# A change to a kernel

A Trainium2 kernel in raw Bass. Each change is traced through the code before it is run; then its result is given, and at the end why.

## The inputs

The reference program's inputs, by name, type and shape:

~~~text
x: float32 [1354, 256]
adj: float32 [1354, 1354]
L0_gnn_Wq: float32 [256, 256]
L0_gnn_bq: float32 [256]
L0_gnn_Wk: float32 [256, 256]
L0_gnn_bk: float32 [256]
L0_gnn_Wv: float32 [256, 256]
L0_gnn_bv: float32 [256]
L1_gnn_W_sa: float32 [256, 256]
L1_gnn_a_sa: float32 [1, 512]
L1_gnn_W_gcnb: float32 [256, 256]
L1_gnn_b_gcnb: float32 [256]
L1_gnn_Wa: float32 [1, 512]
L1_gnn_ba: float32 [1]
L1_gnn_Wb: float32 [1, 512]
L1_gnn_bb: float32 [1]
L2_gnn_W: float32 [256, 256]
L2_gnn_b: float32 [256]
L3_gnn_W: float32 [256, 256]
L3_gnn_U: float32 [256, 256]
~~~

## The kernel

This version passes the check below. Parts that the changes do not touch are left out, as marked.

~~~python
from contextlib import ExitStack
import concourse.bass as bass
from concourse import mybir
ALU = mybir.AluOpType
ACT = mybir.ActivationFunctionType
AX_X = mybir.AxisListType.X
F32 = mybir.dt.float32
F32R = mybir.dt.float32r
BF16 = mybir.dt.bfloat16
P = 128
N = 1354
D = 256
C = D // P
NB = -(-N // P)
LAST = N - (NB - 1) * P
W = D + 2
WA = D + 4
BANK = 512
PER = BANK // P
NG = -(-NB // PER)
NT = NG * NB
CW = [min(BANK, N - g * BANK) for g in range(NG)]
# ... lines 23 to 25 left out
RING = 3
# ... lines 27 to 32 left out
def rows(b):
    return LAST if b == NB - 1 else P
def blocks(g):
    return range(g * PER, min((g + 1) * PER, NB))
def last_of(g):
    return blocks(g)[-1] + 1
# ... lines 39 to 42 left out
        self.scores, self.shifts, self.moved, self.values, self.sums = scores, shifts, moved, values, sums
B0 = Banks([0, 1], [2, 3], [3, 7], [6, 5], [4, 5, 6, 7])
B3 = Banks([4, 5], [6, 7], [6, 7], [1, 2], [0, 1, 2, 3])
TURNED = [[2, 4, 1, 0] + [2, 4] * 3 + [2], [3, 3, 7, 3, 7, 3, 7, 3, 3, 3, 3], [7, 3] * 4 + [7, 6, 7], [3, 4] * 4 + [3, 0, 3]]
XB_BANKS, XA_BANKS = [4, 5, 6, 7], [0, 1, 2, 3]
# ... lines 48 to 53 left out
def graph_layers_kernel(nc, x, adjT, wq, wk, wvT, wsa, wgcn, w2, w3, w3T, u3T, asa, cols, rws, eye, out):
    with ExitStack() as ctx:
        def sb(name, shape, dt=F32, home=ctx):
            return home.enter_context(nc.sbuf_tensor(name, shape, dt))
        def sem(name):
            return ctx.enter_context(nc.semaphore(name))
        def sems(name, n):
            return [sem(f"{name}{k}") for k in range(n)]
        def f(ap):
            return ap.bitcast(F32)
        x_sb = sb("x_sb", [P, NB, D])
        adjT_sb = sb("adjT_sb", [P, NB, N])
# ... lines 66 to 83 left out
        wb_hi, wb_lo = sb("wb_hi", [P, C, W], F32R), sb("wb_lo", [P, C, W], F32R)
        raw_a, raw_b = sb("raw_a", [P, C, WA]), sb("raw_b", [P, C, W])
        gram = sb("gram", [P, C, D])
        w3T_sb, u3T_sb = sb("w3T_sb", [P, C, D]), sb("u3T_sb", [P, C, D])
        rows_sb = sb("rows_sb", [P, 3 * D + 2])
# ... lines 89 to 98 left out
        r_all = sb("r_all", [P, NG * PER])
        mx = sb("mx", [P, 2, PER])
        mxr = sb("mxr", [P, 2, PER])
# ... lines 102 to 108 stand in the diff
        rs1 = sb("rs1", [P, NB])
        rsi = sb("rsi", [P, NB])
        sal = sb("sal", [P, NB])
        deg = sb("deg", [P, NB])
        rdeg = sb("rdeg", [P, NB])
        hT = [t[:, 0:C * N].rearrange("p (c n) -> p c n", c=C) for t in (big_hi, big_lo)]
        g = [t[:, :].rearrange("p (b w) -> p b w", w=W) for t in (big_hi, big_lo)]
        tT = [t[:, 0:C * N].rearrange("p (c n) -> p c n", c=C) for t in (mid_hi, mid_lo)]
        hb = [t[:, :].rearrange("p (b c n) -> p b c n", c=C, n=P) for t in (mid_hi, mid_lo)]
        at = [t[:, 0:RING * BANK].rearrange("p (r n) -> p r n", r=RING) for t in (mid_hi, mid_lo)]
        def staged(k):
            return s_sb[:, k, :].rearrange("p (c n) -> p c n", c=C)
        wq_sb, wk_sb = staged(11), staged(12)
        bq_rep = s_sb[:, 14, 0:C * P].rearrange("p (c n) -> p c n", c=C)
# ... lines 123 to 129 stand in the diff
        def slot3(n):
            k = n % SLOTS3
            return (s_sb[:, k, :] if k < SLOTS else more[:, k - SLOTS, :])[0:rows(n % NB), 0:CW[n // NB]]
        def sum1(n):
            return s_sb[0:rows(n % NB), 9 + n % 6, 0:CW[n // NB]]
        def ring(t, n):
            return t[0:rows(n % NB), n % RING, 0:CW[n // NB]]
# ... lines 137 to 142 stand in the diff
            if layer in (0, 3):
                return [t[:, :, b * P:b * P + rows(b)] for t in hT]
            return [t[:, b, :, 0:rows(b)] for t in hb]
        ps = ctx.enter_context(nc.psum_tensor("ps", [P, 8, BANK], F32))
# ... lines 147 to 150 left out
        cols_in, ident_in, w_in, wv_in, lw_in, row_in = (sem(n) for n in ("cols_in", "ident_in", "w_in", "wv_in", "lw_in",
                                                                          "row_in"))
        wsa_in, wg_in, w2_in, w3_in, asa_in = (sem(n) for n in ("wsa_in", "wg_in", "w2_in", "w3_in", "asa_in"))
        x_in, a_in = sems("x_in", NG), sems("a_in", 6)
        out_sent, pads_set, consts_set, prep_v = sem("out_sent"), sem("pads_set"), sem("consts_set"), sem("prep_v")
        gq_mm, rcol_mm, bcol_mm, uw_mm, gram_mm = (sem(n) for n in ("gq_mm", "rcol_mm", "bcol_mm", "uw_mm", "gram_mm"))
        rcol_set, bqk_set, uw_set, gram_set, wlr_set, wext_set = (
            sem(n) for n in ("rcol_set", "bqk_set", "uw_set", "gram_set", "wlr_set", "wext_set"))
        whi, wlo = sems("whi", 7), sems("wlo", 7)
        st, mv, veps, rstd, ln = (sem(n) for n in ("st", "mv", "veps", "rstd", "ln"))
        zd, zt, hhi, hlo = (sem(n) for n in ("zd", "zt", "hhi", "hlo"))
        x_add = sems("x_add", 4)
        t_mm, t_hi, t_lo = sems("t_mm", 2), sems("t_hi", 2), sems("t_lo", 2)
        v_mm, vhi, vlo = sems("v_mm", 2), sems("vhi", 2), sem("vlo")
        s_mm, s_add, s_max, s_sub = sems("s_mm", 2), sems("s_add", 2), sems("s_max", 2), sems("s_sub", 2)
        mt_mm, mx_red, mx_sum, mx_set, mb_mm = (sems("mt_mm", 2), sems("mx_red", 2), sem("mx_sum"), sems("mx_set", 2),
                                                sems("mb_mm", 2))
        phi, pf, plo, agg = sem("phi"), sems("pf", 2), sem("plo"), sems("agg", 2)
        bv_add, rinv_set = sem("bv_add"), sems("rinv_set", 2)
        idle_set = sem("idle_set")
# ... lines 171 to 177 stand in the diff
        zz_set, zz_max, t2_set, ez_set, al_set, ral_set, t2_scaled = (
            sem(n) for n in ("zz_set", "zz_max", "t2_set", "ez_set", "al_set", "ral_set", "t2_scaled"))
        rs_set, rsi_set, sal_set, joined, th_set = (sem(n) for n in ("rs_set", "rsi_set", "sal_set", "joined", "th_set"))
        p2_mm, biased, h2hi, h2lo, mask2, agg2 = (sem(n) for n in ("p2_mm", "biased", "h2hi", "h2lo", "mask2", "agg2"))
        eye_add, w_set, tot_add, tot_mm = sem("eye_add"), sem("w_set"), sem("tot_add"), sem("tot_mm")
        def wait(eng, s, value):
            if value > 0:
                eng.wait_ge(s, value)
# ... lines 186 to 191 left out
        def _(sp):
            def weight(dst, src, signal):
                sp.dma_start(dst, src.rearrange("(c p) n -> p c n", p=P)).then_inc(signal, 16)
            def x_part(b0, b1, signal):
                sp.dma_start(x_sb[:, b0:b1, :],
                             x[b0 * P:b1 * P, :].rearrange("(b p) d -> p b d", p=P)).then_inc(signal, 16)
            def adj_part(gi, j0, j1, signal):
                at_ = slice(gi * BANK, gi * BANK + CW[gi])
                sp.dma_start(adjT_sb[:, j0:j1, at_], adjT[:, j0:j1, at_]).then_inc(signal, 16)
# ... lines 201 to 209 left out
            sp.dma_start(x_sb[0:LAST, NB - 1, :], x[(NB - 1) * P:N, :]).then_inc(x_in[2], 16)
# ... lines 211 to 214 left out
            sp.dma_start(rows_sb[:, :], rws.partition_broadcast(P)).then_inc(row_in, 16)
# ... lines 216 to 227 left out
            for b in range(NB):
                sp.wait_ge(x_add[3], b + 1)
# ... lines 230 to 232 left out
        def _(pool):
# ... lines 234 to 237 left out
            def norm(layer, gi):
                b0, b1 = blocks(gi)[0], last_of(gi)
                pool.wait_ge(veps, NG * layer + gi + 1)
                pool.tensor_tensor(mr_all[:, b0:b1, 1], mr_all[:, b0:b1, 1], mhalf[:, 0:1].broadcast_to((P, b1 - b0)),
                                   ALU.pow).then_inc(rstd, 1)
                pool.wait_ge(rstd, NG * layer + gi + 1)
                pool.tensor_tensor(mr_all[:, b0:b1, 0], mr_all[:, b0:b1, 0], mr_all[:, b0:b1, 1],
                                   ALU.mult).then_inc(ln, 1)
            def add_bv(b):
                pool.wait_ge(zd, b + 1)
                pool.tensor_tensor(x_sb[0:rows(b), b, :], x_sb[0:rows(b), b, :], bv_row[0:rows(b), :],
                                   ALU.add).then_inc(bv_add, 1)
            for gi in range(NG):
                norm(0, gi)
            pool.wait_ge(row_in, 16)
            pool.tensor_scalar(bv_row, bv_row, 0.5, None, ALU.add).then_inc(half_add, 1)
            pool.wait_ge(half_add, 1)
            for b in range(NB):
                add_bv(b)
            norm(1, 0)
            norm(1, 1)
            def sides(gi):
# ... lines 260 to 273 stand in the diff
            adj_lo(1)
            adj_lo(3)
            adj_lo(5)
            adj_lo(7)
            sides(2)
            for k in range(LEAD, NT + LEAD):
                if k + 1 < NT and (k + 1) % 2:
# ... lines 281 to 285 left out
            def values2_lo(b):
                pool.wait_ge(h2hi, b + 1)
                pool.tensor_tensor(v_lo[0:rows(b), b, 0:D], vb[0:rows(b), b % 4, :], f(v_hi[0:rows(b), b, 0:D]),
                                   ALU.subtract).then_inc(h2lo, 1)
            def plus_eye(b):
                r, n = rows(b), (b // PER) * NB + b
                pool.wait_ge(mask2, n + 1)
                pool.tensor_tensor(adjT_sb[0:r, b, b * P:b * P + r], adjT_sb[0:r, b, b * P:b * P + r], ident[0:r, 0:r],
                                   ALU.add).then_inc(eye_add, 1)
# ... lines 295 to 308 left out
            def add_total(n):
                gi, j = n // NB, n % NB
                pool.wait_ge(w_set, n + 1)
                if j:
                    wait(pool, tot_add, 10 * gi + j - 1)
                    r = total[0:rows(j), gi % 2, 0:CW[gi]]
                    pool.tensor_tensor(r, r, slot3(n), ALU.add).then_inc(tot_add, 1)
# ... lines 316 to 318 left out
        def _(act):
            def split(k, dst, src, scale=1.0):
                act.activation(dst, src, ACT.Copy, scale=scale).then_inc(whi[k], 1)
            def z(b, layer):
                act.wait_ge(ln, NG * layer + b // PER + 1)
                wait(act, zt, NB * layer + b - 3)
                act.activation(z_buf[:, b % 4, :], x_sb[:, b, :], ACT.Identity, bias=mr_all[:, b, 0:1],
                               scale=mr_all[:, b, 1:2]).then_inc(zd, 1)
            def h_hi(b, layer):
                act.wait_ge(zt, NB * layer + b + 1)
                if layer == 1 and b == 0:
                    act.wait_ge(s_mm[0], NT)
                if layer == 2 and b == 0:
                    act.wait_ge(xb_mm, NT)
                act.activation(h_block(b, layer)[0], turned(b, layer)[:, :, 0:rows(b)], ACT.Relu).then_inc(hhi, 1)
            def t_hi_part(gi, a):
                for m, bank in enumerate((B3 if a else B0).moved):
                    dst = tT[0][:, m, gi * BANK:gi * BANK + CW[gi]]
                    act.wait_ge(t_mm[a], 2 * gi + m + 1)
                    if a:
                        act.activation(dst, ps[:, bank, 0:CW[gi]], ACT.Copy, scale=TINY).then_inc(t_hi[a], 1)
                    else:
                        act.activation(dst, ps[:, bank, 0:CW[gi]], ACT.Identity, bias=bqk[:, m:m + 1]).then_inc(t_hi[a], 1)
            def values(b, a):
# ... lines 343 to 345 left out
                act.activation(dst, ps[0:rows(b), bank, 0:D], ACT.Copy).then_inc(vhi[a], 1)
            def exps(n):
                act.wait_ge(s_sub[0], n + 1)
                wait(act, agg[0], n - 2)
                act.activation(ring(p_hi, n), slot(n), ACT.Exp, scale=2.0).then_inc(phi, 1)
                act.activation(slot(n), slot(n), ACT.Exp, scale=2.0).then_inc(pf[0], 1)
            def nonzero(k):
                wait(act, nz_sum, k)
                if k == 0:
                    act.wait_ge(wext_set, 1)
                    for part in a_in:
                        act.wait_ge(part, 16)
                act.activation(nz[0:rows(k), 0:N], adjT_sb[0:rows(k), k, :], ACT.Sign).then_inc(nz_set, 1)
            def degree(k):
                u = nz[0:rows(k), 0:N]
                act.wait_ge(nz_set, k + 1)
# ... lines 362 to 369 stand in the diff
                act.activation(sx[0:rows(b), b, :], ps[0:rows(b), bank, D:WA], ACT.Copy).then_inc(sx_set, 1)
                act.wait_ge(agg[0], 2 * NB + b + 1)
                act.activation(v_hi[0:rows(b), b, 0:D], ps[0:rows(b), bank, 0:D], ACT.Copy).then_inc(h1hi, 1)
            def lay_left(gi):
                act.wait_ge(left_mm, gi + 1)
                act.wait_ge(plo, 2 * SLOTS + gi + 1)
                bank = item_bank("left", gi)
                act.activation(left[:, gi, 0:CW[gi]], ps[:, bank, 0:CW[gi]], ACT.Copy).then_inc(left_set, 1)
                b0, b1 = blocks(gi)[0], last_of(gi)
                act.wait_ge(sx_set, b1)
                act.activation(e_left[:, b0:b1], sx[:, b0:b1, 1], ACT.Exp, scale=SLOPE).then_inc(el_set, 1)
# ... lines 381 to 398 left out
                    t_hi_part(1, 0)
                if s == 9:
                    t_hi_part(2, 0)
# ... lines 402 to 408 stand in the diff
                        nonzero((s - 13) // 2)
                if s == 14:
                    act.wait_ge(wext_set, 1)
                    act.wait_ge(wsa_in, 16)
                    act.wait_ge(t_mm[0], 2 * NG)
# ... lines 414 to 418 left out
                    split(3, wb_hi[:, :, :], raw_b[:, :, :])
                if 33 <= s < 37:
# ... lines 421 to 426 stand in the diff
                    z(s - 36, 1)
                    h1_hi(s - 40)
# ... lines 429 to 433 left out
                    lay_left(0)
            def adj_hi(n):
# ... lines 436 to 442 stand in the diff
                j = n % NB
                act.wait_ge(right_set, j // PER + 1)
# ... lines 445 to 450 stand in the diff
                act.activation(ez[:, b0:b1, :], zz[:, b0:b1, :], ACT.Exp, scale=-1.0).then_inc(ez_set, 1)
            def scale_b(gi):
                act.wait_ge(ral_set, gi + 1)
                for b in blocks(gi):
                    u, r = t2[0:rows(b), gi % 2, b % PER, :], rows(b)
                    act.wait_ge(t2_set, b + 1)
                    act.activation(u, u, ACT.Copy, scale=ral[0:r, b, 1:2]).then_inc(t2_scaled, 1)
            def tanh(gi):
                for b in blocks(gi):
                    u = t2[0:rows(b), gi % 2, b % PER, :]
# ... lines 461 to 490 left out
            lay_left(2)
            adj_hi(8)
# ... lines 493 to 498 stand in the diff
                    exp1(m + 2)
                for gi in range(NG):
                    if k == NB * gi + 12:
                        gates_exp(gi)
                    if k == NB * gi + 14:
# ... lines 504 to 509 stand in the diff
                    split(4, wa_hi[:, :, 0:D], raw_a[:, :, 0:D])
                if 27 <= k < 31:
# ... lines 512 to 516 left out
                if k == 36:
                    act.wait_ge(uw_mm, 1)
                    act.activation(gram[:, :, :], ps[:, 4, :].rearrange("p (c n) -> p c n", c=C),
                                   ACT.Copy).then_inc(uw_set, 1)
                if k == 39:
                    act.wait_ge(gram_mm, 1)
                    act.activation(gram[:, :, :], ps[:, 5, :].rearrange("p (c n) -> p c n", c=C),
                                   ACT.Copy).then_inc(gram_set, 1)
            def values2(b):
                act.wait_ge(biased, b + 1)
                act.wait_ge(xa_mm, NT)
                act.activation(v_hi[0:rows(b), b, 0:D], vb[0:rows(b), b % 4, :], ACT.Copy).then_inc(h2hi, 1)
# ... lines 529 to 588 left out
        def _(dve):
# ... lines 590 to 614 left out
            def t_lo_part(gi, a):
                for m, bank in enumerate((B3 if a else B0).moved):
# ... lines 617 to 622 left out
                    else:
                        dve.scalar_tensor_tensor(out=tT[1][:, m, at_], in0=ps[:, bank, 0:CW[gi]], scalar=bqk[:, m:m + 1],
                                                 in1=f(tT[0][:, m, at_]), op0=ALU.add, op1=ALU.subtract).then_inc(
                                                     t_lo[a], 1)
            def values_lo(b):
# ... lines 628 to 630 left out
                dve.tensor_tensor(v_lo[0:r, b, 0:D], ps[0:r, bank, 0:D], f(v_hi[0:r, b, 0:D]), ALU.subtract).then_inc(vlo, 1)
            def add(n):
                gi, j = n // NB, n % NB
                dve.wait_ge(a_in[(0 if j < 3 else 1 if j < 6 else 2 if j < 9 else 3) if gi == 0 else 3 + gi], 16)
                dve.wait_ge(s_mm[0], n + 1)
                wait(dve, plo, n - SLOTS + 1)
                if n == 11:
                    dve.wait_ge(bcol_mm, 1)
                dve.tensor_tensor(slot(n), ps[0:rows(j), B0.scores[n % 2], 0:CW[gi]], adj_tile(n),
                                  ALU.add).then_inc(s_add[0], 1)
            def top(gi, a, op):
# ... lines 642 to 647 left out
                if a == 0:
                    r = r_all[:, gi * PER:gi * PER + k]
                    dve.wait_ge(mx_red[0], gi + 1)
                    dve.tensor_tensor(mxr[:, gi % 2, 0:k], mxr[:, gi % 2, 0:k], r, ALU.add).then_inc(mx_sum, 1)
                    dve.wait_ge(mx_sum, gi + 1)
                    dve.tensor_tensor(mx[:, gi % 2, 0:k], mxr[:, gi % 2, 0:k], r, ALU.subtract).then_inc(mx_set[0], 1)
            def running(n, a, op):
# ... lines 655 to 658 left out
                m, mine = m_sb[0:rows(j), gi % 2, 0:CW[gi]], slot3 if a else slot
                if j == 1:
                    wait(dve, mt_mm[a], gi - 1)
# ... lines 662 to 665 left out
            def shift(n, a):
                gi, j = n // NB, n % NB
                bank, mine = (B3 if a else B0).shifts[gi % 2], slot3 if a else slot
                dve.wait_ge(mb_mm[a], gi + 1)
                dve.wait_ge(s_max[a], 10 * (gi + 1))
                dve.tensor_tensor(mine(n), mine(n), ps[0:rows(j), bank, 0:CW[gi]], ALU.subtract).then_inc(s_sub[a], 1)
            def weights_lo(n):
                dve.wait_ge(pf[0], n + 1)
                wait(dve, agg[0], n - 2)
                dve.tensor_tensor(ring(p_lo, n), slot(n), f(ring(p_hi, n)), ALU.subtract).then_inc(plo, 1)
# ... lines 676 to 693 stand in the diff
                dve.tensor_tensor(v_lo[0:r, b, 0:D], ps[0:r, bank, 0:D], f(v_hi[0:r, b, 0:D]),
                                  ALU.subtract).then_inc(h1lo, 1)
            dve.memset(m_sb[:, :, :], 0.0).then_inc(idle_set, 1)
            dve.memset(f(v_hi[:, :, D:D + 1]), 1.0)
            dve.memset(f(v_hi[:, :, D + 1:W]), 0.0)
            dve.memset(f(v_lo[:, :, D:W]), 0.0)
            dve.memset(raw_b[:, :, D + 1:W], 0.0)
            dve.memset(ones[:, :], 1.0)
            dve.memset(deg[:, :], 1.0)
            dve.memset(r_all[:, :], 0.0)
            dve.memset(sx[:, :, :], 0.0)
            dve.memset(zz[:, :, :], 0.0)
            dve.memset(rs1[:, :], 1.0)
            dve.wait_ge(cols_in, 16)
            for c in range(C):
                dve.tensor_copy(bq_rep[:, c, :], bq_col[:, c:c + 1].broadcast_to((P, P)))
            dve.tensor_copy(raw_a[:, :, D + 2:D + 3], cols_sb[:, 3, :].unsqueeze(2))
            dve.tensor_copy(raw_a[:, :, D + 3:WA], cols_sb[:, 5, :].unsqueeze(2)).then_inc(prep_v, 1)
            def first_stats(gi):
                dve.wait_ge(x_in[gi], 32 if gi == NG - 1 else 16)
# ... lines 714 to 719 left out
            for b in range(4):
                dve.tensor_scalar(z_buf[:, b, :], x_sb[:, b, :], mr_all[:, b, 1:2], mr_all[:, b, 0:1], ALU.mult,
                                  ALU.add).then_inc(zd, 1)
# ... lines 723 to 737 left out
            def weights1():
# ... lines 739 to 741 left out
                for c in range(C):
                    for s in range(2):
                        wait(dve, wlr_set, 2 * c + s)
# ... lines 745 to 760 left out
            def weights1_b():
                dve.wait_ge(wlo[1], 1)
                dve.tensor_copy(raw_b[:, :, D:D + 1], cols_sb[:, 2, :].unsqueeze(2))
                dve.tensor_copy(raw_b[:, :, D + 1:W], cols_sb[:, 4, :].unsqueeze(2)).then_inc(wext_set, 1)
            for s in range(NB, NT + LAG - 1):
# ... lines 766 to 793 left out
                if s == 38:
                    stats(7, 1)
                    for b in range(4, 8):
# ... lines 797 to 802 stand in the diff
                    h1_lo(s - 40)
                if 42 <= s < 46:
# ... lines 805 to 817 stand in the diff
                    dve.wait_ge(plo, NT)
                dve.tensor_scalar(sum1(n), adj_tile(n), 0.0, FAR, ALU.is_equal, ALU.mult).then_inc(masked, 1)
            def ramp(n):
                gi, j = n // NB, n % NB
                dve.wait_ge(masked, n + 1)
                dve.wait_ge(left_set, gi + 1)
                dve.wait_ge(sx_set, j + 1)
                dve.scalar_tensor_tensor(out=sum1(n), in0=left[0:rows(j), gi, 0:CW[gi]], scalar=sx[0:rows(j), j, 0:1],
                                         in1=sum1(n), op0=ALU.add, op1=ALU.max).then_inc(ramp_done, 1)
            def e_lo_part(n):
                dve.wait_ge(e_f, n + 1)
# ... lines 829 to 845 stand in the diff
                dve.wait_ge(ez_set, gi + 1)
                dve.tensor_scalar(ez[:, b0:b1, :], ez[:, b0:b1, :], 1.0, None, ALU.add).then_inc(al_set, 1)
                dve.wait_ge(al_set, gi + 1)
                dve.reciprocal(ral[:, b0:b1, :], ez[:, b0:b1, :]).then_inc(ral_set, 1)
            def join(gi):
# ... lines 851 to 860 stand in the diff
                dve.tensor_tensor(sal[:, b0:b1], ral[:, b0:b1, 0], rsi[:, b0:b1], ALU.mult).then_inc(sal_set, 1)
                dve.wait_ge(sal_set, gi + 1)
                for b in blocks(gi):
                    r, bank, u = rows(b), XA_BANKS[b % PER], t2[0:rows(b), gi % 2, b % PER, :]
                    dve.wait_ge(t2_scaled, b + 1)
                    dve.scalar_tensor_tensor(out=u, in0=ps[0:r, bank, 0:D], scalar=sal[0:r, b:b + 1], in1=u, op0=ALU.mult,
                                             op1=ALU.add).then_inc(joined, 1)
            def add_gated(gi):
                for b in blocks(gi):
                    r = rows(b)
                    dve.wait_ge(th_set, b + 1)
                    dve.scalar_tensor_tensor(out=x_sb[0:r, b, :], in0=t2[0:r, gi % 2, b % PER, :], scalar=0.5,
                                             in1=x_sb[0:r, b, :], op0=ALU.mult, op1=ALU.add).then_inc(x_add[1], 1)
            h1_lo(4)
            add_out(2)
            for b in blocks(2):
                stats(b, 1)
            for b in blocks(2):
# ... lines 879 to 903 left out
            for k in range(LEAD, NT + LEAD):
                m = k - LEAD
                for gi in range(NG):
# ... lines 907 to 910 left out
                if m + 1 < NT:
                    e_lo_part(m + 1)
                if m + 3 < NT:
                    mask(m + 3)
                    ramp(m + 3)
                if k + 1 < NT and (k + 1) % 2 == 0:
                    adj_lo(k + 1)
                for gi in range(NG):
                    if k == NB * gi + 13:
                        gates(gi)
                    if gi < 2 and k == NB * gi + 21:
                        add_gated(gi)
# ... lines 923 to 928 stand in the diff
                    h_lo(k - 36, 2)
            def bias2(b):
                r, bank = rows(b), P2_BANKS[b % 2]
                dve.wait_ge(p2_mm, b + 1)
                wait(dve, h2lo, b - 3)
                dve.tensor_tensor(vb[0:r, b % 4, :], ps[0:r, bank, 0:D], b2_row[0:r, :], ALU.add).then_inc(biased, 1)
            def mask_2(n):
                wait(dve, agg2, n - 5)
                dve.wait_ge(xa_mm, NT)
                dve.tensor_scalar(mask_tile(n), adj_tile(n), 0.0, None, ALU.not_equal).then_inc(mask2, 1)
            def out2(gi):
                dve.wait_ge(agg2, NB * (gi + 1))
                for b in blocks(gi):
                    r, bank = rows(b), G2_BANKS[gi][b % PER]
                    dve.wait_ge(rdeg_set, 1)
                    dve.scalar_tensor_tensor(out=x_sb[0:r, b, :], in0=ps[0:r, bank, 0:D], scalar=rdeg[0:r, b:b + 1],
                                             in1=x_sb[0:r, b, :], op0=ALU.mult, op1=ALU.add).then_inc(x_add[2], 1)
# ... lines 946 to 1046 left out
        def _(pe):
# ... lines 1048 to 1071 left out
            def values(b, a):
# ... lines 1073 to 1075 left out
                if a:
                    wait(pe, vhi[1], b - 1)
                else:
                    wait(pe, vlo, b - 1)
                n = D if a else W
                project(ps[0:rows(b), bank, 0:n], b, layer, (wb_hi, wb_lo), n).then_inc(v_mm[a], 1)
            def make_t(gi, a):
                layer = 3 if a else 0
                pe.wait_ge(hlo, NB * layer + last_of(gi))
                for m, bank in enumerate((B3 if a else B0).moved):
                    wait(pe, t_lo[a], 2 * (gi - 1) + m + 1)
# ... lines 1087 to 1092 left out
            def score(n, a):
                gi, j = n // NB, n % NB
                banks, layer = (B3, 3) if a else (B0, 0)
                pe.wait_ge(t_lo[a], 2 * gi + 2)
                pe.wait_ge(hlo, NB * layer + (max(j + 1, 8) if a else j + 1))
                wait(pe, s_add[a], n - 1)
# ... lines 1099 to 1103 left out
                ins.then_inc(s_mm[a], 1)
            def turn_max(gi, a):
                bank = (B3 if a else B0).shifts[gi % 2]
                pe.wait_ge(s_max[a], 10 * (gi + 1))
                if gi == 2:
                    pe.wait_ge(s_sub[a], NB)
                    if a:
                        pe.wait_ge(rinv_set[1], PER)
                for b in blocks(gi):
# ... lines 1113 to 1115 left out
            def spread_max(gi, a):
                bank = (B3 if a else B0).shifts[gi % 2]
                pe.wait_ge(mx_set[a], gi + 1)
                for b in blocks(gi):
                    k = b % PER
# ... lines 1121 to 1129 stand in the diff
                    mine = slice((b % PER) * P, (b % PER) * P + rows(b))
                    out_ap = ps[0:rows(b), banks[b % PER], 0:cols_]
                    pe.matmul(out_ap, left_[0][0:k, n % RING, mine], right_[0][0:k, j, 0:cols_], start=(j == 0), stop=False)
                    pe.matmul(out_ap, left_[0][0:k, n % RING, mine], right_[1][0:k, j, 0:cols_], start=False, stop=False)
                before_lo()
                for b in blocks(gi):
                    mine = slice((b % PER) * P, (b % PER) * P + rows(b))
                    ins = pe.matmul(ps[0:rows(b), banks[b % PER], 0:cols_], left_[1][0:k, n % RING, mine],
                                    right_[0][0:k, j, 0:cols_], start=False, stop=(j == NB - 1))
                return ins
            def aggregate0(n):
                gi = n // NB
                pe.wait_ge(phi, n + 1)
                if n == 0:
                    pe.wait_ge(hlo, NB)
                    pe.wait_ge(vlo, NB)
                    pe.wait_ge(t_lo[0], 2 * NG)
                weighted(n, B0.sums, (p_hi, p_lo), (v_hi, v_lo), W, lambda: pe.wait_ge(plo, n + 1),
                         x_add[0]).then_inc(agg[0], 1)
# ... lines 1149 to 1184 left out
            def item(kind, b):
# ... lines 1186 to 1192 left out
                else:
# ... lines 1194 to 1196 left out
                    elif kind_ == "h":
                        pe.wait_ge(h1lo, b_ + 1)
                        pe.wait_ge(sx_set, b_ + 1)
                    else:
                        pe.wait_ge(left_set, b_ + 1)
                return bank
            def project_g(b):
# ... lines 1204 to 1206 left out
                project(ps[0:rows(b), bank, 0:W], b, 1, (wb_hi, wb_lo), W).then_inc(g_mm, 1)
# ... lines 1208 to 1212 left out
            def lay_left(gi):
                bank = item("left", gi)
                pe.wait_ge(sx_set, last_of(gi))
# ... lines 1216 to 1218 left out
                ins.then_inc(left_mm, 1)
            for s in range(NB, NT + LAG):
# ... lines 1221 to 1231 left out
                if s == 37:
                    pe.wait_ge(x_add[0], 2 * PER)
# ... lines 1234 to 1245 left out
                if 45 <= s:
                    project_h(s - 41)
            def aggregate_b(n):
# ... lines 1249 to 1259 stand in the diff
                pe.wait_ge(h1lo, n % NB + 1)
                if n == 0:
                    pe.wait_ge(left_set, NG)
                    pe.wait_ge(h1lo, NB)
                    pe.wait_ge(hlo, 2 * NB)
                weighted(n, XA_BANKS, (p_hi, p_lo), (v_hi, v_lo), W, lambda: pe.wait_ge(e_lo, n + 1),
# ... lines 1266 to 1268 left out
            aggregate_b(0)
            aggregate_b(1)
            turn(8, 1)
            aggregate_b(2)
            turn(9, 1)
            project_g(8)
            aggregate_b(3)
            turn(10, 1)
            project_g(9)
            aggregate_b(4)
            project_g(10)
            aggregate_b(5)
            project_h(8)
            project_h(9)
            aggregate_b(6)
            project_h(10)
# ... lines 1285 to 1293 stand in the diff
                    turn(0, 2)
                    turn(1, 2)
                if k == 37:
# ... lines 1297 to 1301 left out
                if k == 35:
                    pe.wait_ge(lw_in, 32)
                    pe.wait_ge(t2_set, NB)
# ... lines 1305 to 1308 left out
            def project2(b):
                pe.wait_ge(hlo, 2 * NB + b + 1)
                pe.wait_ge(wlo[4], 1)
                if b < 2:
                    pe.wait_ge(t2_set, NB)
# ... lines 1314 to 1317 left out
            def aggregate2(n):
# ... lines 1319 to 1327 left out
                if n == 2 * NB:
                    pe.wait_ge(x_add[2], PER)
# ... lines 1330 to 1364 left out
            def aggregate3(n):
# ... lines 1366 to 1371 left out
                if n % NB == 0:
                    wait(pe, x_add[3], last_of(gi - 1) if gi else 0)
# ... lines 1374 to 1386 left out
            for s in range(NT + LAG):
# ... lines 1388 to 1391 left out
                if s == 0:
                    pe.wait_ge(x_add[2], NB)
# ... lines 1394 to 1404 left out
                for gi in range(NG):
                    if s == NB * gi + 11:
                        if gi < 2:
                            pe.wait_ge(t_lo[1], 2 * NG)
# ... lines 1409 to 1413 left out
                for gi in range(NG):
# ... lines 1415 to 1417 left out
def kernel(**inputs):
    import numpy as _np
    import concourse.bacc as _bacc
    from concourse import mybir as _mybir
    from concourse.bass_utils import run_bass_kernel_spmd as _run
# ... lines 1423 to 1428 stand in the diff
        "wsa": a["L1_gnn_W_sa"], "wgcn": a["L1_gnn_W_gcnb"], "w2": a["L2_gnn_W"],
        "w3": a["L3_gnn_W"], "w3T": a["L3_gnn_W"].T, "u3T": a["L3_gnn_U"].T,
        "asa": a["L1_gnn_a_sa"].reshape(2, D),
# ... lines 1432 to 1442 left out
    args.append(nc.dram_tensor("out_dram", (N, D), _mybir.dt.float32, kind="ExternalOutput").ap())
# ... lines 1444 to 1446 left out
~~~

## The check

Each version is built for the chip and then run in the instruction-level simulator with its race detector on. The run must end, and the outputs must be finite and agree with the reference within bounds. A version can fail by a data race, a semaphore race, a deadlock, NaN or inf, wrong values, a read of memory that it has not written, or a refusal by the build. The simulator fills memory that was never written with NaN and refuses most reads of bytes that still belong to an earlier tile.

## Change 1, to the kernel above

~~~diff
--- before.py
+++ after.py
@@ -102,7 +102,6 @@
         rinv = sb("rinv", [P, NB])
         sx = sb("sx", [P, NB, 4])
         minus_r, e_left = sb("minus_r", [P, NB]), sb("e_left", [P, NB])
-        ext = sb("ext", [P, NB, 2])
         zz = sb("zz", [P, NB, 2])
         ez = sb("ez", [P, NB, 2])
         ral = sb("ral", [P, NB, 2])
@@ -123,7 +122,7 @@
         left = s_sb[:, 0:3, :]
         t2 = s_sb[:, 3:7, :].rearrange("p (u h) (b d) -> p u (h b) d", u=2, d=D)
         vb = m_sb[:, :, :].rearrange("p u (h d) -> p (u h) d", d=D)
-        bv_row, b2_row, bg_row, bab = rows_sb[:, 0:D], rows_sb[:, D:2 * D], rows_sb[:, 2 * D:3 * D], rows_sb[:, 3 * D:]
+        bv_row, b2_row, g_row = rows_sb[:, 0:D], rows_sb[:, D:2 * D], rows_sb[:, 2 * D:]
         bq_col, bk_col = cols_sb[:, 0, :], cols_sb[:, 1, :]
         def slot(n):
             return s_sb[0:rows(n % NB), n % SLOTS, 0:CW[n // NB]]
@@ -137,6 +136,13 @@
         def adj_tile(n):
             gi, j = n // NB, n % NB
             return adjT_sb[0:rows(j), j, gi * BANK:gi * BANK + CW[gi]]
+        def rows_b(j):
+            return rows(j) + (1 if j == NB - 1 else 0)
+        def adj_ring(t, n):
+            return t[0:rows_b(n % NB), n % RING, 0:CW[n // NB]]
+        def adj_tile_b(n):
+            gi, j = n // NB, n % NB
+            return adjT_sb[0:rows_b(j), j, gi * BANK:gi * BANK + CW[gi]]
         def mask_tile(n):
             return (p_hi if n % 6 < 3 else p_lo)[0:rows(n % NB), n % 3, 0:CW[n // NB]]
         def h_block(b, layer):
@@ -171,7 +177,7 @@
         nz_set, nz_sum, rdeg_set = sem("nz_set"), sem("nz_sum"), sem("rdeg_set")
         g_mm, ghi, glo, h_mm, h1hi, h1lo, sx_set = (
             sem(n) for n in ("g_mm", "ghi", "glo", "h_mm", "h1hi", "h1lo", "sx_set"))
-        left_mm, left_set, ext_set, half_add = sem("left_mm"), sem("left_set"), sem("ext_set"), sem("half_add")
+        left_mm, left_set, half_add, row_hi, row_lo = (sem(n) for n in ("left_mm", "left_set", "half_add", "row_hi", "row_lo"))
         right_set, el_set, el_eps = sem("right_set"), sem("el_set"), sem("el_eps")
         ahi, alo, alo_odd, xb_mm, xa_mm = sem("ahi"), sem("alo"), sem("alo_odd"), sem("xb_mm"), sem("xa_mm")
         masked, ramp_done, e_hi, e_f, e_lo = (sem(n) for n in ("masked", "ramp_done", "e_hi", "e_f", "e_lo"))
@@ -260,14 +266,12 @@
                 b0, b1 = blocks(gi)[0], last_of(gi)
                 pool.wait_ge(sx_set, b1)
                 pool.tensor_scalar(minus_r[:, b0:b1], sx[:, b0:b1, 0], -SLOPE, None, ALU.mult).then_inc(right_set, 1)
-                pool.tensor_tensor(ext[:, b0:b1, :], sx[:, b0:b1, 2:4], bab.unsqueeze(1).broadcast_to((P, b1 - b0, 2)),
-                                   ALU.add).then_inc(ext_set, 1)
                 pool.wait_ge(el_set, gi + 1)
                 pool.tensor_scalar(e_left[:, b0:b1], e_left[:, b0:b1], EPS, None, ALU.mult).then_inc(el_eps, 1)
             def adj_lo(n):
                 pool.wait_ge(ahi, n + 1)
                 wait(pool, xb_mm, n - 2)
-                pool.tensor_tensor(ring(at[1], n), adj_tile(n), f(ring(at[0], n)), ALU.subtract).then_inc(alo_odd, 1)
+                pool.tensor_tensor(adj_ring(at[1], n), adj_tile_b(n), f(adj_ring(at[0], n)), ALU.subtract).then_inc(alo_odd, 1)
             sides(0)
             norm(1, 2)
             sides(1)
@@ -362,8 +366,14 @@
                 act.activation(u, u, ACT.Square, accum_out=deg[0:rows(k), k:k + 1]).then_inc(nz_sum, 1)
             def g_hi(b):
                 act.wait_ge(g_mm, b + 1)
+                if b == NB - 1:
+                    act.wait_ge(row_lo, 1)
                 bank = item_bank("g", b)
                 act.activation(g[0][0:rows(b), b, :], ps[0:rows(b), bank, 0:W], ACT.Copy).then_inc(ghi, 1)
+            def g_row_hi():
+                act.wait_ge(row_in, 16)
+                act.wait_ge(s_mm[0], NT)
+                act.activation(g[0][64:LAST + 1, NB - 1, :], g_row[64:LAST + 1, :], ACT.Copy).then_inc(row_hi, 1)
             def h1_hi(b):
                 act.wait_ge(h_mm, b + 1)
                 bank = item_bank("h", b)
@@ -402,7 +412,7 @@
             for s in range(NB, NT + 13):
                 if s >= 13:
                     exps(s - 13)
-                if 13 <= s < 13 + 2 * NB:
+                if 13 <= s < 23:
                     if (s - 13) % 2:
                         degree((s - 13) // 2)
                     else:
@@ -421,6 +431,8 @@
                     z(s - 33, 1)
                 if 36 <= s < 40:
                     h_hi(s - 36, 1)
+                if s == 36:
+                    g_row_hi()
                 if 37 <= s < 41:
                     g_hi(s - 37)
                 if 40 <= s < 44:
@@ -436,7 +448,7 @@
                 wait(act, xb_mm, n - 2)
                 if n < RING:
                     act.wait_ge(h_mm, 2 * n + 2)
-                act.activation(ring(at[0], n), adj_tile(n), ACT.Copy).then_inc(ahi, 1)
+                act.activation(adj_ring(at[0], n), adj_tile_b(n), ACT.Copy).then_inc(ahi, 1)
             def exp1(n):
                 act.wait_ge(ramp_done, n + 1)
                 wait(act, xa_mm, n - 2)
@@ -445,6 +457,13 @@
                 bias = minus_r[0:rows(j), j:j + 1]
                 act.activation(ring(p_hi, n), sum1(n), ACT.Exp, bias=bias, scale=SLOPE - 1.0).then_inc(e_hi, 1)
                 act.activation(sum1(n), sum1(n), ACT.Exp, bias=bias, scale=SLOPE - 1.0).then_inc(e_f, 1)
+            def empty_b(gi):
+                act.wait_ge(xb_mm, NB * (gi + 1))
+                for b in blocks(gi):
+                    if gi == 2:
+                        act.wait_ge(x_add[1], b % PER + 1)
+                    act.activation(t2[0:rows(b), gi % 2, b % PER, :], ps[0:rows(b), XB_BANKS[b % PER], 0:D],
+                                   ACT.Copy).then_inc(t2_set, 1)
             def gates_exp(gi):
                 b0, b1 = blocks(gi)[0], last_of(gi)
                 act.wait_ge(zz_max, gi + 1)
@@ -493,6 +512,9 @@
             adj_hi(9)
             for k in range(LEAD, NT + LEAD):
                 m = k - LEAD
+                for gi in range(NG):
+                    if k == NB * gi + 11:
+                        empty_b(gi)
                 if k + 2 < NT:
                     adj_hi(k + 2)
                 if m + 2 < NT:
@@ -504,6 +526,11 @@
                         scale_b(gi)
                     if gi < 2 and k == NB * gi + 20:
                         tanh(gi)
+                if 10 <= k < 22:
+                    if k % 2:
+                        degree(k // 2)
+                    else:
+                        nonzero(k // 2)
                 if k == 16:
                     act.wait_ge(w2_in, 16)
                     act.wait_ge(h_mm, NB)
@@ -676,18 +703,22 @@
             def add_out(gi):
                 dve.wait_ge(agg[0], NB * (gi + 1))
                 dve.wait_ge(bv_add, NB)
+                b0, b1 = blocks(gi)[0], last_of(gi)
+                banks = slice(B0.sums[0], B0.sums[0] + b1 - b0)
+                dve.reciprocal(rinv[:, b0:b1], ps[:, banks, D]).then_inc(rinv_set[0], 1)
                 for b in blocks(gi):
                     r, bank = rows(b), B0.sums[b % PER]
-                    dve.reciprocal(rinv[0:r, b:b + 1], ps[0:r, bank, D:D + 1]).then_inc(rinv_set[0], 1)
-                for b in blocks(gi):
-                    r, bank = rows(b), B0.sums[b % PER]
-                    dve.wait_ge(rinv_set[0], b + 1)
+                    dve.wait_ge(rinv_set[0], gi + 1)
                     dve.scalar_tensor_tensor(out=x_sb[0:r, b, :], in0=ps[0:r, bank, 0:D], scalar=rinv[0:r, b:b + 1],
                                              in1=x_sb[0:r, b, :], op0=ALU.mult, op1=ALU.add).then_inc(x_add[0], 1)
             def g_lo(b):
                 r, bank = rows(b), item_bank("g", b)
                 dve.wait_ge(ghi, b + 1)
                 dve.tensor_tensor(g[1][0:r, b, :], ps[0:r, bank, 0:W], f(g[0][0:r, b, :]), ALU.subtract).then_inc(glo, 1)
+            def g_row_lo():
+                dve.wait_ge(row_hi, 1)
+                dve.tensor_tensor(g[1][64:LAST + 1, NB - 1, :], g_row[64:LAST + 1, :], f(g[0][64:LAST + 1, NB - 1, :]),
+                                  ALU.subtract).then_inc(row_lo, 1)
             def h1_lo(b):
                 r, bank = rows(b), item_bank("h", b)
                 dve.wait_ge(h1hi, b + 1)
@@ -797,6 +828,8 @@
                         aggr(b, 1)
                 if 36 <= s < 40:
                     h_lo(s - 36, 1)
+                if s == 37:
+                    g_row_lo()
                 if 37 <= s < 41:
                     g_lo(s - 37)
                 if 40 <= s < 44:
@@ -805,13 +838,10 @@
                     h_lo(s - 38, 1)
                 if 43 <= s < 47:
                     g_lo(s - 39)
-                if s == 45:
-                    dve.wait_ge(nz_sum, NB)
-                    dve.reciprocal(rdeg[:, :], deg[:, :]).then_inc(rdeg_set, 1)
             def adj_lo(n):
                 dve.wait_ge(ahi, n + 1)
                 wait(dve, xb_mm, n - 2)
-                dve.tensor_tensor(ring(at[1], n), adj_tile(n), f(ring(at[0], n)), ALU.subtract).then_inc(alo, 1)
+                dve.tensor_tensor(adj_ring(at[1], n), adj_tile_b(n), f(adj_ring(at[0], n)), ALU.subtract).then_inc(alo, 1)
             def mask(n):
                 wait(dve, e_lo, n - 5)
                 if n == 0:
@@ -829,17 +859,12 @@
                 wait(dve, xa_mm, n - 2)
                 dve.tensor_tensor(ring(p_lo, n), sum1(n), f(ring(p_hi, n)), ALU.subtract).then_inc(e_lo, 1)
             def sums_b(gi):
+                b0, b1 = blocks(gi)[0], last_of(gi)
+                banks = slice(XB_BANKS[0], XB_BANKS[0] + b1 - b0)
                 dve.wait_ge(xb_mm, NB * (gi + 1))
-                dve.wait_ge(ext_set, gi + 1)
-                for b in blocks(gi):
-                    r, bank = rows(b), XB_BANKS[b % PER]
-                    dve.tensor_tensor(zz[0:r, b, :], ps[0:r, bank, D:W], ext[0:r, b, :], ALU.add).then_inc(zz_set, 1)
-                    if gi == 2:
-                        dve.wait_ge(x_add[1], b % PER + 1)
-                    dve.tensor_tensor(t2[0:r, gi % 2, b % PER, :], ps[0:r, bank, 0:D], bg_row[0:r, :],
-                                      ALU.add).then_inc(t2_set, 1)
-                b0, b1 = blocks(gi)[0], last_of(gi)
-                dve.wait_ge(zz_set, b1)
+                dve.wait_ge(sx_set, b1)
+                dve.tensor_tensor(zz[:, b0:b1, :], ps[:, banks, D:W], sx[:, b0:b1, 2:4], ALU.add).then_inc(zz_set, 1)
+                dve.wait_ge(zz_set, gi + 1)
                 dve.tensor_scalar(zz[:, b0:b1, :], zz[:, b0:b1, :], -87.0, None, ALU.max).then_inc(zz_max, 1)
             def gates(gi):
                 b0, b1 = blocks(gi)[0], last_of(gi)
@@ -851,10 +876,9 @@
                 b0, b1 = blocks(gi)[0], last_of(gi)
                 dve.wait_ge(xa_mm, NB * (gi + 1))
                 dve.wait_ge(el_eps, gi + 1)
-                for b in blocks(gi):
-                    r, bank = rows(b), XA_BANKS[b % PER]
-                    dve.tensor_tensor(rs1[0:r, b:b + 1], ps[0:r, bank, D:D + 1], e_left[0:r, b:b + 1], ALU.add).then_inc(rs_set, 1)
-                dve.wait_ge(rs_set, b1)
+                banks = slice(XA_BANKS[0], XA_BANKS[0] + b1 - b0)
+                dve.tensor_tensor(rs1[:, b0:b1], ps[:, banks, D], e_left[:, b0:b1], ALU.add).then_inc(rs_set, 1)
+                dve.wait_ge(rs_set, gi + 1)
                 dve.reciprocal(rsi[:, b0:b1], rs1[:, b0:b1]).then_inc(rsi_set, 1)
                 dve.wait_ge(rsi_set, gi + 1)
                 dve.wait_ge(ral_set, gi + 1)
@@ -923,6 +947,9 @@
                     if gi < 2 and NB * gi + 22 <= k < NB * gi + 26:
                         stats(gi * PER + k - NB * gi - 22, 2)
                         aggr(gi * PER + k - NB * gi - 22, 2)
+                if k == 25:
+                    dve.wait_ge(nz_sum, NB)
+                    dve.reciprocal(rdeg[:, :], deg[:, :]).then_inc(rdeg_set, 1)
                 if k == 18:
                     split_lo(4, wa_lo[:, :, 0:D], raw_a[:, :, 0:D], wa_hi[:, :, 0:D])
                 if 36 <= k < 40:
@@ -1121,9 +1148,9 @@
                     ins = pe.transpose(ps[:, bank, k * P:(k + 1) * P], mx[:, gi % 2, k:k + 1].broadcast_to((P, P)),
                                        ident[:, :])
                 ins.then_inc(mb_mm[a], 1)
-            def weighted(n, banks, left_, right_, cols_, before_lo, emptied):
+            def weighted(n, banks, left_, right_, cols_, before_lo, emptied, depth=rows):
                 gi, j = n // NB, n % NB
-                k = rows(j)
+                k = depth(j)
                 for b in blocks(gi):
                     if j == 0 and b >= PER:
                         pe.wait_ge(emptied, b - PER + 1)
@@ -1249,11 +1276,12 @@
                 gi = n // NB
                 pe.wait_ge(ahi, n + 1)
                 pe.wait_ge(glo, n % NB + 1)
+                wait(pe, zz_set, gi)
                 if n == 0:
                     pe.wait_ge(hlo, NB + 8)
                     pe.wait_ge(x_add[0], NB)
                 weighted(n, XB_BANKS, at, g, W, lambda: pe.wait_ge(alo_odd if n % 2 else alo, n // 2 + 1),
-                         t2_set).then_inc(xb_mm, 1)
+                         t2_set, rows_b).then_inc(xb_mm, 1)
             def aggregate_a(n):
                 gi = n // NB
                 pe.wait_ge(e_hi, n + 1)
@@ -1285,9 +1313,11 @@
             lay_left(2)
             aggregate_b(7)
             for k in range(LEAD, NT + LEAD):
-                if k < NT:
+                if k < NT and k % NB:
                     aggregate_b(k)
                 aggregate_a(k - LEAD)
+                if k < NT and k % NB == 0:
+                    aggregate_b(k)
                 if k == 35:
                     pe.wait_ge(t2_set, 8)
                     pe.wait_ge(joined, 8)
@@ -1423,6 +1453,7 @@
     a = {k: _np.asarray(v) for k, v in inputs.items()}
     padded = _np.zeros((NB * P, N), a["adj"].dtype)
     padded[:N] = a["adj"].T
+    padded[N] = 1.0
     laid = {
         "x": a["x"], "adjT": padded.reshape(NB, P, N).transpose(1, 0, 2),
         "wq": a["L0_gnn_Wq"], "wk": a["L0_gnn_Wk"], "wvT": a["L0_gnn_Wv"].T,
~~~

### Trace

1. Hunks in order.
 - `ext` is dropped. `g_row = rows_sb[:, 2 * D:]` replaces `bg_row` and `bab`.
 - `rows_b`, `adj_ring` and `adj_tile_b` give block 10 one more partition (75 against 74).
 - `ext_set` goes; `row_hi` and `row_lo` come.
 - Pool `sides` loses the ext add; `adj_lo` uses the 75-row views.
 - ACT gains `g_row_hi` and a `row_lo` wait in `g_hi(10)`. `nonzero`/`degree` 5..10 move to k=10..21. `empty_b` takes over the t2 write from PSUM.
 - DVE: one reciprocal per group in `add_out`, `g_row_lo`, one zz add and one rs1 add per group, rdeg at k==25.
 - PE: `weighted` gets `depth`, `aggregate_b` waits on `zz_set`, and order is swapped at k=11 and 22.
 - Host: `padded[N] = 1.0`.

2. Constants: N=1354, NB=11, LAST=74, W=258, NG=3, NT=33, CW=512,512,330. `aggregate_b(7)` precedes `for k in range(LEAD, ...)`, and `adj_hi(9)` precedes `adj_hi(k + 2)`, so LEAD=8.

3. Algebra of the extra row. `padded[1354]` lands in block 10, partition 74, for every column. The product gains 1.0 * g[74, 10, :]. `g_row` is 3D+2-2D = 258 wide: the old `bg_row`, then the old `bab`. These were added to columns 0:D and D:W, so the sum is the same. Other printed readers (`adj_tile`, `nonzero`, `plus_eye`) stop at `rows`, so the one is not seen there.

4. Who writes partition 74? `g_row_hi` writes g[0][64:75, 10, :] after row_in and `s_mm[0]` >= 33. Block 10 of g covers columns 2580..2837, overlapping hT up to 2707. Score 32 is the last layer-0 score, and the Trainium skill's TensorE page says matmuls complete in program order, so hT reads are over. `g_row_lo` waits `row_hi`. `g_hi(10)` waits `row_lo`, so rows 64..73 are overwritten only after DVE has read them. `g_lo(10)` waits ghi 11. PE's `glo` >= 11 therefore covers partition 74 of both halves. Start partition 64 is the same quadrant for both DVE inputs. Closed.

5. Partition 74 of the adjacency ring: `adj_hi(10)` and the DVE `adj_lo(10)` use 75 rows, and K=75 in `weighted` matches through `depth`. n=21 and n=32 have j=10 as well; n=21 is odd and goes through Pool's `adj_lo`, also widened. The hi part of 1.0 is exact and the lo part is zero. The old `xb_mm` n-2 and `h_mm` waits cover the extra row, since hb spans all partitions.

6. Does the `row_lo` chain block? ACT at s=36 already waits `s_mm[0]` NT in `h_hi(0, 1)`. DVE serves `g_row_lo` at s=37, and `g_hi(10)` comes later. No cycle.

7. All-partition PSUM reads. In `add_out(2)`, banks 4:7 are read on 128 partitions, while block 10 in bank 6 wrote 74. Rows 74..127 hold block 6's result from gi=1, finite positive sums. `sums_b(2)` finds block 6's XB columns there, with `sx` zeroed by `dve.memset(sx[:, :, :], 0.0)`; the max at -87 keeps the exp finite. `join(2)` reads XA bank 2, again with block 6's rows, plus a positive `e_left`. A `start` matmul clears bits, not data, and the PSUM page calls the old data readable. No never-written byte is read and no NaN forms. Bank 7 or 3 is outside the three-bank slices, so later turns there do not meet them.

8. Semaphore counts. `rinv_set[0]` now reaches 3, waited at gi+1. `zz_set` reaches 3, waited gi+1 on DVE and gi on PE. `rs_set` is waited at gi+1. `t2_set` still reaches 11, all from ACT. No printed wait keeps an old count.

9. Reordering at k=11. PE runs `aggregate_a(3)`, which needs e_hi 4 (ACT k=9) and e_lo 4 (`e_lo_part(3)`, DVE k=10). It then runs `aggregate_b(11)`, needing zz_set 1 and t2_set 1..4. ACT k=11 starts with `empty_b(0)`, needing xb_mm 11, which PE gave at k=10. The call line of `sums_b` is left out; it must precede `gates(0)` at 13. Even at k=12, DVE k=11 needs e_f 5 (ACT k=10), xa_mm 2, ahi 13 (ACT k=10) and xb_mm 10. All are met. k=22 repeats this with xb_mm 22. At k=33 `empty_b(2)` needs x_add[1] 1..3 from `add_gated(0)` at DVE k=21. No deadlock.

10. t2 memory: slots 3..6 of s_sb were layer-0 score slots read by DVE `weights_lo`. ACT now writes them after xb_mm 11, and PE reached that after `aggregate0` with plo 33. Reuse for gi=2 is guarded by the x_add[1] wait. `sum1` uses slots 9..14, disjoint.

11. Reuse of XB banks after gi=2. PE at k==35 waits `t2_set, NB` and later writes bank 4, which ACT reads under `uw_mm`. Formerly t2_set 11 also meant that DVE had read zz; now it means only ACT. Does anything order DVE's zz(2) read before that write? `aggregate_a(27)` at k=35 waits e_lo 28, from `e_lo_part(27)` at DVE k=34. `sums_b(2)` falls at 33 or 34 by step 9's bound and precedes `e_lo_part` in the body. DVE itself waits `zz_set` before going on. The read is ordered. Bank 7 for `turn(0, 2)` is covered by zz_set 2 in `aggregate_b(22)`.

12. `empty_b` (ACT, columns 0:D) and the zz add (DVE, columns D:W) both start at xb_mm NB*(gi+1) and may read one bank together. The PSUM page says that such a read pair raises a collision on silicon. As a memory race it is read against read on disjoint columns; nothing is written. Whether the simulator's detector counts this pair is not settled by the Trainium skill. This stays the largest open risk.

13. Degree split: s=13..22 gives k=0..4 and k=10..21 gives 5..10, each once. DVE at k==25 waits nz_sum 11, given at ACT k=21. `nz`'s home is in left-out lines, so its free span cannot be checked. adjT is altered only after mask2, which needs xa_mm 33.

14. Operands: ps[:, banks, D] is [P, 4] with a bank step, and the engine page allows reading several banks in one instruction. The zz add and the rs1 add each have one PSUM input. Legal.

15. Weighing: no certain fault. The riskiest new access is DVE's zz read against PE's reuse of the banks, closed by `wait(pe, zz_set, gi)` and, for gi=2, by the e_lo wait. The residual doubts are the paired bank reads of step 12 and the unseen home of `nz`. The forecast is a pass.

Verdict before the run: it passes the check (chance of passing: 72 in 100).

### Result

The version failed with a data race.

~~~text
PsumBankConflict: PSUM bank conflict (core 0): DVE READ(ps) and the earlier Activation READ(ps) both use PSUM bank 4, partitions 0-31, and nothing orders them: the earlier instruction is Activation instruction #202 and engine DVE is only synchronized with Activation instructions through #197.
Prior Instruction I-817 : ACT Activation wait:S[xb_mm]>=11 out=[dt.float32@s_sb_set+1536:[[7680, 128], [1, 256]]] in=[dt.float32@ps_set+2048:[[4096, 128], [1, 256]], 0, 1, 0] func=ActivationFunctionType.Copy  update:S[t2_set]++1
Current Instruction I-2153 : DVE TensorTensor wait:S[sx_set]>=4 out=[dt.float32@zz_set:[[22, 128], [1, 8]]] in=[dt.float32@ps_set+2304:[[4096, 128], [512, 4], [1, 2]], dt.float32@sx_set+2:[[44, 128], [4, 4], [1, 2]]] op=AluOpType.add  update:S[zz_set]++1
~~~

## Trying a fix

Step 12 found this pair: Activation #202 is `empty_b(0)` reading bank 4 from offset 2048, and the DVE read is the `zz` add from 2304. DVE knows Activation only through #197. This repair orders the reads; waiting in `empty_b` also makes `t2_set` cover both for PE.

~~~diff
--- before.py
+++ after.py
@@ -460,4 +460,5 @@
             def empty_b(gi):
                 act.wait_ge(xb_mm, NB * (gi + 1))
+                act.wait_ge(zz_set, gi + 1)
                 for b in blocks(gi):
                     if gi == 2:
~~~

Each ACT read of the XB banks now follows the `zz` add of its group, so the pair is ordered for all three groups, and PE's `t2_set` waits cover both readers. No count or space changes. The new risk is a deadlock if the unprinted `sums_b` call comes after DVE's k=12, since `e_lo_part(5)` needs ACT's k=11; `gates_exp` at 12 makes an earlier call likely. Another hidden bank pair weighs more. Chance of passing: 80 in 100.

The patched version passed the check.

The run confirms that `act.wait_ge(zz_set, gi + 1)` orders the two readers in every group without a deadlock; the patched version was not run on a chip. The patch cures the fault and gives up the overlap of the ACT copies with the `zz` add. The waits on `xb_mm` in `empty_b` and on `zz_set` in `aggregate_b` are now implied and harmless. The forecast's place for the `sums_b` call was a guess at left-out lines.

## Why change 1 failed

The deciding rule is on the Trainium skill's PSUM page: two engines on one bank and 32-partition quadrant need an order, reads against reads and disjoint columns included. A shared wait on PE's `xb_mm` gives none. Before the change DVE did both reads. A chip can meet this fault: the page measured PSUM_COLLISION, status 1004, and mostly wrong data when a ScalarE and a VectorE read overlap. The overlap itself depends on timing.

The trace in hindsight. Step 12 found the exact pair, then weighed it as a memory race, "read against read on disjoint columns; nothing is written", and left the rest unsettled. The PSUM page names such reads, so the pair was a fault to mend and not one to forecast past. Both waits on `xb_mm` are printed, and no semaphore orders these two reads.

Step 15 compounded this. Its "no certain fault" is false. It called DVE's read against PE's reuse the riskiest new access and made step 12 a residual doubt. The `wait(pe, zz_set, gi)` it relied on orders PE after DVE, not the ACT and DVE reads of one group against each other.

Step 11 rested the order of gi=2's zz read on a call position that is not printed; in the patched version t2_set 11 implies zz_set 3 and orders it.

To carry over. When a change moves one of two PSUM accesses to another engine, check that a semaphore, or a chain of them, orders the two accesses on each shared bank and quadrant; a shared wait on the producing matmul does not, and disjoint columns or read-only access do not excuse it.
